# A change to a kernel

A Trainium2 kernel in raw Bass. Each change is traced through the code before it is run; then its result is given, and at the end why.

## The inputs

From the reference program:

~~~python
kernel_name = 'mk_dlrm_tower_d1_rec_r8_a581c6'
~~~

The reference program's inputs, by name, type and shape:

~~~text
r_dense_features: float32 [2048, 128]
ids: int32 [2048, 26]
tbl_0: float32 [1250, 128]
tbl_1: float32 [125000, 128]
tbl_2: float32 [12500, 128]
tbl_3: float32 [1250, 128]
tbl_4: float32 [1000, 128]
tbl_5: float32 [1250, 128]
tbl_6: float32 [1250, 128]
tbl_7: float32 [12500, 128]
tbl_8: float32 [1250, 128]
tbl_9: float32 [1000, 128]
tbl_10: float32 [1250, 128]
tbl_11: float32 [1000, 128]
tbl_12: float32 [1000, 128]
tbl_13: float32 [12500, 128]
tbl_14: float32 [1000, 128]
tbl_15: float32 [1250, 128]
tbl_16: float32 [1250, 128]
tbl_17: float32 [12500, 128]
tbl_18: float32 [12500, 128]
tbl_19: float32 [1250, 128]
tbl_20: float32 [1000, 128]
tbl_21: float32 [1000, 128]
tbl_22: float32 [1250, 128]
tbl_23: float32 [12500, 128]
tbl_24: float32 [12500, 128]
tbl_25: float32 [1000, 128]
W_top1: float32 [607, 512]
b_top1: float32 [512]
W_top2: float32 [512, 256]
b_top2: float32 [256]
W_top3: float32 [256, 1]
~~~

## The kernel

This version passes the check below. Parts that the changes do not touch are left out, as marked.

~~~python
from contextlib import ExitStack
import concourse.bass as bass
from concourse import mybir
BATCH, DIM = 2048, 128
ROWS = (1250, 125000, 12500, 1250, 1000, 1250, 1250, 12500, 1250, 1000, 1250, 1000, 1000, 12500, 1000, 1250,
# ... lines 6 to 12 stand in the diff
EVEN_ROWS = PART_ROWS // 16 * 16
VECTORS = FIELDS + 1
DENSE = VECTORS - 1
PAIRS = VECTORS * (VECTORS - 1) // 2
DELTAS = VECTORS // 2
TILE = 128
TILES = 2
CHUNK = TILES * TILE
CHUNKS = BATCH // CHUNK
# ... lines 22 to 27 stand in the diff
CHUNK_GROUPS = CHUNK // QUADS
# ... lines 29 to 55 stand in the diff
KTILES = PAIR_TILES + 1
MTILES1, MTILES2 = HIDDEN1 // 128, HIDDEN2 // 128
HALVES = 2
HALF = CHUNK // HALVES
# ... lines 60 to 62 left out
SLOT = QUADS * CHUNK_GROUPS
# ... lines 64 to 67 left out
def tile_batch(b):
    first = sum(BATCH_SIZES[:b])
    return range(first, first + BATCH_SIZES[b])
def batch_of_row(g):
# ... lines 72 to 79 stand in the diff
    scratch = [nc.dram_tensor(f"scratch{n}", (SLOTS, QUADS, CHUNK_GROUPS), fp32, kind="Internal").ap()
               for n in range(2)]
    with ExitStack() as ctx:
        def sb(name, shape, dt=fp32):
            return ctx.enter_context(nc.sbuf_tensor(name, shape, dt))
        def ps(name, shape):
            return ctx.enter_context(nc.psum_tensor(name, shape, fp32))
        def sem(name):
            return ctx.enter_context(nc.semaphore(name))
# ... lines 89 to 96 stand in the diff
        vectors = sb("vectors", [DIM, TILE_SLOTS * TILE, VECTORS])
        products = sb("products", [128, VECTORS, CHUNK_GROUPS])
        dense_sb = sb("dense_sb", [DIM, 2, CHUNK])
        features = sb("features", [128, KTILES, CHUNK])
        w1_sb = sb("w1_sb", [128, KTILES, HIDDEN1])
        w2_sb = sb("w2_sb", [128, MTILES1, HIDDEN2])
        w3_sb = sb("w3_sb", [128, MTILES2])
# ... lines 104 to 124 stand in the diff
        copied = mlp[:, :, :].rearrange("p a b -> p (a b)").rearrange("p (k d) -> p k d", d=DIM)
        row_of = ps("row_of", [128, BANK])
        ids_loaded = [sem(f"ids_loaded{n}") for n in range(2)]
# ... lines 128 to 133 stand in the diff
        rows_numbered = sem("rows_numbered")
        high_made = sem("high_made")
        table_copied = sem("table_copied")
        low_made = sem("low_made")
# ... lines 138 to 144 stand in the diff
        batch_kept = sem("batch_kept")
        step_ready = sem("step_ready")
        step_kept = sem("step_kept")
        scratch_written = sem("scratch_written")
        last_written = sem("last_written")
        pairs_loaded = sem("pairs_loaded")
        half_loaded = [sem(f"half_loaded{n}") for n in range(HALVES)]
        first_ready = sem("first_ready")
        first_kept = sem("first_kept")
        second_ready = sem("second_ready")
        second_kept = sem("second_kept")
# ... lines 156 to 170 stand in the diff
            for rows_, columns, slot in (
                ((0, VECTORS - 1), (0, VECTORS - 1), VECTORS * (WRAP - VECTORS + 1)),
                ((DELTAS + 1, VECTORS), (VECTORS - DELTAS, VECTORS), (VECTORS + 1) * (DELTAS + 1)),
            ):
                height, width = rows_[1] - rows_[0], columns[1] - columns[0]
                into = bass.AP(scratch[c % 2].tensor, slot * SLOT + at,
# ... lines 177 to 185 left out
        @block.sync
        def _(sp):
            def load_ids(n, tiles):
                sp.dma_start(ids_sb[:, tiles, :],
# ... lines 190 to 210 stand in the diff
                if c >= 2:
                    sp.wait_ge(dense_kept, c - 1)
                sp.dma_start(dense_sb[:, c % 2, :], dense[c * DIM:(c + 1) * DIM, :]).then_inc(dense_loaded[c % 2], 16)
            def write_products(c):
                sp.wait_ge(step_kept, (c + 1) * CHUNK_STEPS)
                if c >= 2:
                    sp.wait_ge(pairs_loaded, 16 * (c - 1))
                for q in range(QUADS):
                    write_quad(sp, c, q, scratch_written)
            def load_pairs(c):
                sp.wait_ge(scratch_written, 16 * SCRATCH_DMAS * (c + 1))
                if c:
                    sp.wait_ge(first_ready, MTILES1 * c)
                sp.dma_start(features[0:PAIR_ROWS, 0:PAIR_TILES, :],
                             scratch[c % 2][FIRST_SLOT:FIRST_SLOT + PAIRS, :, :]
                             .rearrange("(k p) q g -> p k (q g)", p=PAIR_ROWS)).then_inc(pairs_loaded, 16)
            def store_y(c):
                if c < 0:
                    return
                sp.wait_ge(y_kept, c + 1)
                for half in range(HALVES):
                    first = c * CHUNK + half * HALF
                    sp.dma_start(out[first:first + HALF, :].rearrange("b o -> o b"),
                                 hidden2[half * STRIP:half * STRIP + 1, 1, 0:HALF]).then_inc(out_written, 16)
            def write_last(half):
                sp.wait_ge(step_kept, LAST * CHUNK_STEPS + (half + 1) * TILE_STEPS)
# ... lines 237 to 240 left out
            def load_last(half):
                if half:
                    sp.wait_ge(scratch_written, 16 * (SCRATCH_DMAS * (LAST + 2) - QUAD_DMAS))
                    sp.wait_ge(last_written, 16 * QUAD_DMAS)
                else:
                    sp.wait_ge(scratch_written, 16 * SCRATCH_DMAS * (LAST + 1))
                    sp.wait_ge(first_ready, MTILES1 * LAST)
# ... lines 248 to 251 left out
            def store_last(half):
                first = LAST * CHUNK + half * HALF
                sp.wait_ge(y_kept, LAST + half + 1)
# ... lines 255 to 259 left out
            load_table(1)
            load_ids(1, slice(TILES, ALL_TILES))
            load_hot_ids(0, 1)
            load_table(2)
            load_table(3)
# ... lines 265 to 303 stand in the diff
            write_last(1)
            load_last(1)
            store_last(0)
            store_last(1)
            sp.wait_ge(out_written, 16 * HALVES * CHUNKS)
        @block.gpsimd
        def _(pool):
            nc.gpsimd.memset(identity[:, :], 0.0).then_inc(constants_made, 1)
            for n, parts in enumerate(KINDS):
                first = sum(KINDS[:n])
# ... lines 314 to 319 left out
            def gather(tile, b):
                last = tile * TILE_ROWS + tile_batch(b)[-1]
                if last >= RING:
                    pool.wait_ge(batch_ready, batch_of_row(last - RING) + 1)
                for v in tile_batch(b):
# ... lines 325 to 328 left out
                    ).then_inc(rows_loaded[tile % TILES * TILE_BATCHES + b], 16)
# ... lines 330 to 337 left out
        def _(pe):
            def turn(t, b):
                if t >= ALL_TILES:
                    return
                n = t * TILE_BATCHES + b
                batch = tile_batch(b)
                pe.wait_ge(rows_loaded[t % TILES * TILE_BATCHES + b], (t // TILES + 1) * 16 * len(batch))
                if n:
                    pe.wait_ge(batch_kept, n)
                for m, v in enumerate(batch):
# ... lines 348 to 375 stand in the diff
                for g in range(STEP_GROUPS):
                    at = of_tile(c * TILES + t) + (of_step * STEP_GROUPS + g) * QUADS
                    for q in range(QUADS):
                        one = vectors[:, at + q, :]
                        to = q * STRIP
                        last = nc.tensor.matmul(banks[to:to + VECTORS, s, g * VECTORS:(g + 1) * VECTORS],
                                                one, one, start=True, stop=True, tile_position=(0, to))
                last.then_inc(step_ready, 1)
            def first_layer(c, m):
# ... lines 385 to 396 left out
                for k in range(KTILES):
                    height = PAIR_ROWS if k < PAIR_TILES else DIM
                    last = nc.tensor.matmul(mlp[:, m % 2, 0:CHUNK], w1_sb[0:height, k, m * 128:(m + 1) * 128],
                                            features[0:height, k, :], start=(k == 0), stop=(k == KTILES - 1))
                last.then_inc(first_ready, 1)
            def second_layer(c, m):
                if c < 0:
                    return
                if m == 0:
                    pe.wait_ge(first_kept, MTILES1 * (c + 1))
                for k in range(MTILES1):
                    last = nc.tensor.matmul(mlp[:, m, 0:CHUNK], w2_sb[:, k, m * 128:(m + 1) * 128], hidden1[:, k, :],
                                            start=(k == 0), stop=(k == MTILES1 - 1))
                last.then_inc(second_ready, 1)
            def last_layer(c):
                if c < 0:
                    return
                for m in range(MTILES2):
                    pe.wait_ge(second_kept, MTILES2 * c + m + 1)
                    for half in range(HALVES):
                        to = half * STRIP
                        last = nc.tensor.matmul(mlp[to:to + 1, 0, 0:HALF], w3_sb[:, m:m + 1],
                                                hidden2[:, m, :].rearrange("d (q g) -> d q g", q=QUADS)[:, :, groups_of(half)],
                                                start=(m == 0), stop=(m == MTILES2 - 1),
                                                tile_position=(0, to))
                last.then_inc(y_ready, 1)
            def last_layers(half):
                firsts, seconds = MTILES1 * (LAST + half), MTILES2 * (LAST + half)
                for m in range(MTILES1):
# ... lines 426 to 433 left out
                    for k in range(KTILES):
                        height = PAIR_ROWS if k < PAIR_TILES else DIM
                        last = nc.tensor.matmul(mlp[:, m % 2, 0:HALF], w1_sb[0:height, k, m * 128:(m + 1) * 128],
                                                features[0:height, k, samples_of(half)],
                                                start=(k == 0), stop=(k == KTILES - 1))
                    last.then_inc(first_ready, 1)
                if half == 0:
                    pe.wait_ge(step_kept, CHUNKS * CHUNK_STEPS)
                else:
                    pe.wait_ge(second_kept, seconds)
                for k in range(MTILES1):
                    pe.wait_ge(first_kept, firsts + k + 1)
                    for m in range(MTILES2):
                        last = nc.tensor.matmul(banks[:, m, 0:HALF], w2_sb[:, k, m * 128:(m + 1) * 128],
                                                hidden1[:, k, samples_of(half)],
                                                start=(k == 0), stop=(k == MTILES1 - 1))
                        if k == MTILES1 - 1:
                            last.then_inc(second_ready, 1)
                if half:
                    pe.wait_ge(y_kept, LAST + half)
                for m in range(MTILES2):
                    pe.wait_ge(second_kept, seconds + m + 1)
                    last = nc.tensor.matmul(banks[0:1, MTILES2, 0:HALF], w3_sb[:, m:m + 1],
# ... lines 457 to 563 stand in the diff
        def _(dve):
# ... lines 565 to 596 stand in the diff
                else:
                    dve.wait_ge(low_made, HOT)
                dve.wait_ge(dense_loaded[c % 2], 16 * (c // 2 + 1))
                halves = 1 if c < LAST else HALVES
                nc.vector.tensor_copy(features[:, PAIR_TILES, :].rearrange("d (h q g) -> d h q g", h=halves, q=QUADS),
                                      dense_sb[:, c % 2, :].rearrange("d (h g q) -> d h q g", h=halves, q=QUADS))\
                    .then_inc(dense_kept, 1)
            dve.wait_ge(constants_made, CONSTANTS)
            nc.vector.tensor_copy(row_of[:, 0:sum(KINDS)], row_of_int[:, :]).then_inc(rows_numbered, 1)
            dve.wait_ge(rows_numbered, 1)
# ... lines 607 to 636 stand in the diff
                if h:
# ... lines 638 to 659 stand in the diff
                nc.scalar.activation(
                    vectors[:, at:at + TILE, batch[0]:batch[-1] + 1].rearrange("d s v -> d v s"),
                    moved[:, 0:len(batch) * TILE].rearrange("d (v s) -> d v s", s=TILE), ACT.Copy)\
                    .then_inc(batch_kept, 1)
            def keep_step(c, s):
                n = c * CHUNK_STEPS + s
                first = s * STEP_GROUPS
                if n == 0:
                    act.wait_ge(low_made, HOT)
                if s == 0 and c:
                    act.wait_ge(scratch_written, 16 * SCRATCH_DMAS * c)
                act.wait_ge(step_ready, n + 1)
                nc.scalar.activation(
                    products[0:PRODUCT_ROWS, ::-1, first:first + STEP_GROUPS].rearrange("p x g -> p g x"),
                    banks[0:PRODUCT_ROWS, s, 0:STEP_GROUPS * VECTORS]
                    .rearrange("p (g x) -> p g x", g=STEP_GROUPS),
                    ACT.Copy).then_inc(step_kept, 1)
            def keep_first(c, m):
                if c < 0:
# ... lines 679 to 684 stand in the diff
            def keep_second(c, m):
                if c < 0:
                    return
                if m == 0:
                    if c == 0:
                        act.wait_ge(weights_summed, 1)
                    else:
                        act.wait_ge(out_written, 16 * HALVES * c)
                act.wait_ge(second_ready, MTILES2 * c + m + 1)
                nc.scalar.activation(hidden2[:, m, :], mlp[:, m, 0:CHUNK], ACT.Relu, bias=b2_sb[:, m:m + 1])\
                    .then_inc(second_kept, 1)
            def keep_y(c):
                if c < 0:
                    return
                act.wait_ge(y_ready, c + 1)
                nc.scalar.activation(
                    hidden2[0:Y_ROWS, 1, 0:HALF].rearrange("o (g q) -> o q g", q=QUADS),
                    mlp[0:Y_ROWS, 0, 0:HALF].rearrange("o (q g) -> o q g", q=QUADS), ACT.Copy).then_inc(y_kept, 1)
            def keep_last(half):
# ... lines 704 to 713 left out
                for m in range(MTILES2):
                    act.wait_ge(second_ready, seconds + m + 1)
                    nc.scalar.activation(hidden2[:, m, samples], banks[:, m, 0:HALF], ACT.Relu,
                                         bias=b2_sb[:, m:m + 1]).then_inc(second_kept, 1)
                act.wait_ge(y_ready, LAST + half + 1)
# ... lines 719 to 847 stand in the diff
    at = {}
    for a in range(VECTORS):
        for b in range(a + 1, VECTORS):
            at[a, b] = DIM + len(at)
    reference = [f + 1 for f in GATHERED + ONE_HOT] + [0]
# ... lines 853 to 858 left out
def kernel(**inputs):
# ... lines 860 to 872 left out
    ids_of_field = declare("ids_of_field",
                           chunk_by_chunk(_np.asarray(inputs["ids"])[:, ONE_HOT]).reshape(CHUNKS, -1))
    tables = [declare(f"tbl_{f}", inputs[f"tbl_{f}"]) for f in range(FIELDS)]
# ... lines 876 to 883 left out
~~~

## The check

Each version is built for the chip and then run in the instruction-level simulator with its race detector on. The run must end, and the outputs must be finite and agree with the reference within bounds. A version can fail by a data race, a semaphore race, a deadlock, NaN or inf, wrong values, a read of memory that it has not written, or a refusal by the build. The simulator fills memory that was never written with NaN and refuses most reads of bytes that still belong to an earlier tile.

## Change 1, to the kernel above

~~~diff
--- before.py
+++ after.py
@@ -6,7 +6,7 @@
         1250, 12500, 12500, 1250, 1000, 1000, 1250, 12500, 12500, 1000)
 FIELDS = len(ROWS)
 SHORT, LONG = 1000, 1250
-LONGS = [f for f in range(FIELDS) if ROWS[f] == LONG][:2]
+LONGS = [f for f in range(FIELDS) if ROWS[f] == LONG][:1]
 ONE_HOT = [f for f in range(FIELDS) if ROWS[f] == SHORT] + LONGS
 GATHERED = [f for f in range(FIELDS) if f not in ONE_HOT]
 PART_ROWS = 125
@@ -22,6 +22,10 @@
 ALL_TILES = CHUNKS * TILES
 LAST = CHUNKS - 1
 BANK = 512
+SPAN = BANK
+SPAN_CHUNKS = SPAN // CHUNK
+SPAN_TILES = SPAN // TILE
+SPANS = BATCH // SPAN
 QUADS = 4
 STRIP = 32
 PRODUCT_ROWS = STRIP * (QUADS - 1) + VECTORS
@@ -29,27 +33,23 @@
 STEP_GROUPS = 16
 TILE_STEPS = TILE // QUADS // STEP_GROUPS
 CHUNK_STEPS = TILES * TILE_STEPS
-BATCH_SIZES = (4, 4, 4, 4)
+BATCH_SIZES = (4, 4, 3, 3, 3)
 TILE_ROWS = len(GATHERED)
 TILE_BATCHES = len(BATCH_SIZES)
 assert sum(BATCH_SIZES) == TILE_ROWS
 CHUNK_BATCHES = TILES * TILE_BATCHES
 RING = TILES * TILE_ROWS
-TILE_SLOTS = 3
-PAIR = BANK // CHUNK
+TILE_SLOTS = SPAN_TILES
 HOT = len(ONE_HOT)
-HOT_PAIRS = -(-HOT // PAIR)
-WIDTHS = [min(PAIR, HOT - PAIR * j) for j in range(HOT_PAIRS)]
-PARTS = [ROWS[ONE_HOT[PAIR * j]] // PART_ROWS for j in range(HOT_PAIRS)]
-FIRST_PART = [sum(WIDTHS[n] * PARTS[n] for n in range(j)) for j in range(HOT_PAIRS + 1)]
-FIRST_MASK = [sum(PARTS[:j]) for j in range(HOT_PAIRS + 1)]
-MASKS = FIRST_MASK[-1]
+PARTS = [ROWS[f] // PART_ROWS for f in ONE_HOT]
+FIRST_PART = [sum(PARTS[:h]) for h in range(HOT + 1)]
+MASKS = FIRST_PART[-1]
 COPIED_PARTS = 2 * BANK // DIM
 MASK_RING = 8
 ID_RING = 5
 BANKS = 4
 assert CHUNK_STEPS == BANKS
-KINDS = [ROWS[SHORT_] // PART_ROWS for SHORT_ in (ONE_HOT[0], ONE_HOT[-1])]
+KINDS = sorted(set(PARTS))
 HIDDEN1, HIDDEN2 = 512, 256
 PAIR_TILES = 3
 PAIR_ROWS = PAIRS // PAIR_TILES
@@ -72,8 +72,7 @@
     tile, v = divmod(g, TILE_ROWS)
     return tile * TILE_BATCHES + max(b for b in range(TILE_BATCHES) if tile_batch(b)[0] <= v)
 def part_of(h, k):
-    j, m = divmod(h, PAIR)
-    return FIRST_PART[j] + m * PARTS[j] + k
+    return FIRST_PART[h] + k
 def build(nc, dense, ids, ids_of_field, tables, w1, b1, w2, b2, w3, out):
     fp32, fp32r, int32 = mybir.dt.float32, mybir.dt.float32r, mybir.dt.int32
     ALU, ACT = mybir.AluOpType, mybir.ActivationFunctionType
@@ -89,8 +88,8 @@
         identity = sb("identity", [128, 128])
         row_of_int = sb("row_of_int", [128, sum(KINDS)], int32)
         ids_sb = sb("ids_sb", [TILE, ALL_TILES, FIELDS], int32)
-        hot_ids = sb("hot_ids", [128, ID_RING, PAIR * CHUNK], int32)
-        masks = sb("masks", [PART_ROWS, MASK_RING, PAIR * CHUNK], fp32r)
+        hot_ids = sb("hot_ids", [128, ID_RING, SPAN], int32)
+        masks = sb("masks", [PART_ROWS, MASK_RING, SPAN], fp32r)
         high = sb("high", [PART_ROWS, FIRST_PART[-1], DIM], fp32r)
         low = sb("low", [PART_ROWS, FIRST_PART[-1], DIM], fp32r)
         rows = sb("rows", [TILE, RING, DIM])
@@ -104,21 +103,21 @@
         b1_sb = sb("b1_sb", [128, MTILES1])
         b2_sb = sb("b2_sb", [128, MTILES2])
         hidden1 = sb("hidden1", [128, MTILES1, CHUNK])
-        table_sb = sb("table_sb", [128, PARTS[0] * DIM])
         hidden2 = sb("hidden2", [128, MTILES2, CHUNK])
         w1_again = hidden2[:, :, :].rearrange("p m n -> p (m n)")
-        spare = ((vectors[:, 2 * TILE:3 * TILE, :].rearrange("p s v -> p (s v)"), (0, 1, 8)),
-                 (table_sb, (2,)),
-                 (products[:, :, :].rearrange("p x g -> p (x g)"), (9,)),
+        LAST_TILE_TABLES = (0, 1, 2)
+        FIRST_LAYER_TABLES = (4, 5)
+        spare = ((vectors[:, 3 * TILE:4 * TILE, :].rearrange("p s v -> p (s v)"), LAST_TILE_TABLES),
+                 (products[:, :, :].rearrange("p x g -> p (x g)"), (8,)),
                  (w2_sb[:, :, :].rearrange("p k n -> p (k n)"), (3,)),
-                 (w1_sb[:, :, :].rearrange("p k n -> p (k n)"), (4, 5)),
+                 (w1_sb[:, :, :].rearrange("p k n -> p (k n)"), FIRST_LAYER_TABLES),
                  (features[:, :, :].rearrange("p k n -> p (k n)"), (6,)),
                  (hidden1[:, :, :].rearrange("p k n -> p (k n)"), (7,)))
         def stage(h):
             for place, hs in spare:
                 if h in hs:
-                    at = sum(PARTS[before // PAIR] for before in hs[:hs.index(h)]) * DIM
-                    return place[:, at:at + PARTS[h // PAIR] * DIM].rearrange("p (k d) -> p k d", d=DIM)
+                    at = sum(PARTS[before] for before in hs[:hs.index(h)]) * DIM
+                    return place[:, at:at + PARTS[h] * DIM].rearrange("p (k d) -> p k d", d=DIM)
         moved = ps("moved", [128, BANK])
         banks = ps("banks", [128, BANKS, BANK])
         mlp = ps("mlp", [128, 2, BANK])
@@ -128,6 +127,7 @@
         hot_ids_loaded = [sem(f"hot_ids_loaded{n}") for n in range(ID_RING)]
         dense_loaded = [sem(f"dense_loaded{n}") for n in range(2)]
         table_loaded = [sem(f"table_loaded{n}") for n in range(HOT)]
+        first_loaded = sem("first_loaded")
         weights_loaded = sem("weights_loaded")
         constants_made = sem("constants_made")
         rows_loaded = [sem(f"rows_loaded{b}") for b in range(CHUNK_BATCHES)]
@@ -138,7 +138,7 @@
         weights_summed = sem("weights_summed")
         mask_made = sem("mask_made")
         mask_used = sem("mask_used")
-        pair_kept = sem("pair_kept")
+        field_kept = sem("field_kept")
         dense_placed = sem("dense_placed")
         dense_kept = sem("dense_kept")
         batch_ready = sem("batch_ready")
@@ -156,15 +156,13 @@
         y_ready = sem("y_ready")
         y_kept = sem("y_kept")
         out_written = sem("out_written")
-        WEIGHTS = 7
+        FIRST_WEIGHTS = 3
+        WEIGHTS = 4
         CONSTANTS = 4
         def of_tile(t):
             return t % TILE_SLOTS * TILE
-        def of_chunk(c, v, count):
-            first, second = of_tile(TILES * c), of_tile(TILES * c + 1)
-            whole = vectors[:, first:first + 1, v:v + 1]
-            return bass.AP(whole.tensor, whole.offset,
-                           [list(whole.ap[0]), [1, count], [(second - first) * VECTORS, TILES], [VECTORS, TILE]])
+        def of_chunk(c):
+            return slice(of_tile(TILES * c), of_tile(TILES * c) + CHUNK)
         def write_quad(engine, c, q, written, half=None):
             groups = slice(0, CHUNK_GROUPS) if half is None else groups_of(half)
             at = q * CHUNK_GROUPS if half is None else half * HALF + q * HALF_GROUPS
@@ -190,21 +188,22 @@
                              ids[tiles.start * TILE:tiles.stop * TILE, :].rearrange("(t p) f -> p t f", p=TILE))\
                     .then_inc(ids_loaded[n], 16)
             def load_table(h):
-                table, parts = tables[ONE_HOT[h]], PARTS[h // PAIR]
+                table, parts = tables[ONE_HOT[h]], PARTS[h]
                 for p in (slice(0, EVEN_ROWS), slice(EVEN_ROWS, PART_ROWS)):
                     sp.dma_start(stage(h)[p, :, :],
                                  table[p.start * parts:p.stop * parts, :].rearrange("(p k) d -> p k d", k=parts))\
                         .then_inc(table_loaded[h], 16)
-            def load_hot_ids(c, j):
-                n = c * HOT_PAIRS + j
-                if c >= CHUNKS:
-                    return
+            def load_hot_ids(i, h):
+                if i >= SPANS:
+                    return
+                n = i * HOT + h
                 if n >= ID_RING:
-                    c_, j_ = divmod(n - ID_RING, HOT_PAIRS)
-                    sp.wait_ge(mask_made, c_ * MASKS + FIRST_MASK[j_ + 1])
-                first, size = j * PAIR * CHUNK, WIDTHS[j] * CHUNK
-                sp.dma_start(hot_ids[:, n % ID_RING, 0:size],
-                             ids_of_field[c:c + 1, first:first + size].broadcast_to([128, size])).then_inc(hot_ids_loaded[n % ID_RING], 16)
+                    i_, h_ = divmod(n - ID_RING, HOT)
+                    sp.wait_ge(mask_made, i_ * MASKS + FIRST_PART[h_ + 1])
+                of_span = bass.AP(ids_of_field.tensor, i * SPAN_CHUNKS * HOT * CHUNK + h * CHUNK,
+                                  [[0, 128], [HOT * CHUNK, SPAN_CHUNKS], [1, CHUNK]])
+                sp.dma_start(hot_ids[:, n % ID_RING, :].rearrange("p (c n) -> p c n", n=CHUNK), of_span)\
+                    .then_inc(hot_ids_loaded[n % ID_RING], 16)
             def load_dense(c):
                 if c >= CHUNKS:
                     return
@@ -265,39 +264,54 @@
             load_hot_ids(0, 2)
             load_table(4)
             load_table(5)
-            load_dense(0)
+            load_hot_ids(0, 3)
             load_table(6)
             load_table(7)
-            load_hot_ids(0, 3)
+            load_hot_ids(0, 4)
             load_table(8)
-            load_hot_ids(0, 4)
-            load_table(9)
-            sp.wait_ge(low_made, HOT)
+            load_dense(0)
+            load_dense(1)
+            load_hot_ids(0, 5)
+            load_hot_ids(0, 6)
+            sp.wait_ge(low_made, FIRST_LAYER_TABLES[-1] + 1)
             for into, source in (
                 (w1_sb[0:PAIR_ROWS, 0:PAIR_TILES, :], w1[0:PAIRS, :].rearrange("(k p) n -> p k n", p=PAIR_ROWS)),
                 (w1_sb[:, PAIR_TILES, :], w1[PAIRS:PAIRS + DIM, :]),
                 (w1_again, w1[PAIRS + DIM:PAIRS + 2 * DIM, :]),
+            ):
+                sp.dma_start(into, source).then_inc(first_loaded, 16)
+            load_hot_ids(0, 7)
+            load_hot_ids(0, 8)
+            for into, source in (
                 (w2_sb[:, :, :], w2.rearrange("(k p) n -> p k n", p=128)),
                 (w3_sb[:, :], w3),
                 (b1_sb[:, :], b1),
                 (b2_sb[:, :], b2),
             ):
                 sp.dma_start(into, source).then_inc(weights_loaded, 16)
-            load_dense(1)
-            for j in range(HOT_PAIRS):
-                load_hot_ids(1, j)
-            def chunk(i):
-                write_products(i - 1)
-                load_pairs(i - 1)
-                load_hot_ids(i + 1, 0)
-                load_hot_ids(i + 1, 1)
-                load_dense(i + 1)
-                store_y(i - 2)
-                load_hot_ids(i + 1, 2)
-                load_hot_ids(i + 1, 3)
-                load_hot_ids(i + 1, 4)
-            for i in range(1, CHUNKS):
-                chunk(i)
+            for h in range(ID_RING):
+                load_hot_ids(1, h)
+            def first_half(i):
+                c = SPAN_CHUNKS * i
+                write_products(c)
+                store_y(c - 1)
+                load_pairs(c)
+            def second_half(i):
+                c = SPAN_CHUNKS * i + 1
+                write_products(c)
+                load_hot_ids(i + 1, 5)
+                load_pairs(c)
+                store_y(c - 1)
+                load_dense(c + 1)
+                load_dense(c + 2)
+                for h in range(6, HOT):
+                    load_hot_ids(i + 1, h)
+                for h in range(ID_RING):
+                    load_hot_ids(i + 2, h)
+            for i in range(SPANS - 1):
+                first_half(i)
+                second_half(i)
+            first_half(SPANS - 1)
             write_last(0)
             load_last(0)
             store_y(LAST - 1)
@@ -348,28 +362,29 @@
                     last = nc.tensor.transpose(moved[:, m * TILE:(m + 1) * TILE],
                                                rows[:, (t * TILE_ROWS + v) % RING, :], identity[:, :])
                 last.then_inc(batch_ready, 1)
-            def look_up(c, j):
-                if c == 0:
-                    pe.wait_ge(low_made, PAIR * j + WIDTHS[j])
-                elif j < BANKS:
-                    pe.wait_ge(step_kept, (c - 1) * CHUNK_STEPS + j + 1)
-                if j >= BANKS:
-                    pe.wait_ge(pair_kept, c * HOT_PAIRS + j - BANKS + 1)
-                for k in range(PARTS[j]):
-                    mask = c * MASKS + FIRST_MASK[j] + k
+            def look_up(i, h):
+                if i == 0:
+                    pe.wait_ge(low_made, h + 1)
+                elif h < BANKS:
+                    pe.wait_ge(step_kept, (SPAN_CHUNKS * i - 1) * CHUNK_STEPS + h + 1)
+                if h >= BANKS:
+                    pe.wait_ge(field_kept, i * HOT + h - BANKS + 1)
+                for k in range(PARTS[h]):
+                    mask = i * MASKS + FIRST_PART[h] + k
                     pe.wait_ge(mask_made, mask + 1)
-                    for m in range(WIDTHS[j]):
-                        for part in (high, low):
-                            last = nc.tensor.matmul(banks[:, j % BANKS, m * CHUNK:(m + 1) * CHUNK], part[:, part_of(j * PAIR + m, k), :],
-                                                    masks[:, mask % MASK_RING, m * CHUNK:(m + 1) * CHUNK],
-                                                    start=(part is high and m == 0 and k == 0),
-                                                    stop=(part is low and m == WIDTHS[j] - 1 and k == PARTS[j] - 1))
+                    for part in (high, low):
+                        last = nc.tensor.matmul(banks[:, h % BANKS, :], part[:, part_of(h, k), :],
+                                                masks[:, mask % MASK_RING, :],
+                                                start=(part is high and k == 0),
+                                                stop=(part is low and k == PARTS[h] - 1))
                     last.then_inc(mask_used, 1)
             def multiply(c, s):
                 if s == 0:
                     pe.wait_ge(batch_kept, c * CHUNK_BATCHES + TILE_BATCHES)
-                    pe.wait_ge(pair_kept, (c + 1) * HOT_PAIRS)
+                    pe.wait_ge(field_kept, (c // SPAN_CHUNKS + 1) * HOT)
                     pe.wait_ge(dense_placed, c + 1)
+                if c % SPAN_CHUNKS:
+                    pe.wait_ge(step_kept, (c - 1) * CHUNK_STEPS + s + 1)
                 if s == TILE_STEPS:
                     pe.wait_ge(batch_kept, (c + 1) * CHUNK_BATCHES)
                 t, of_step = divmod(s, TILE_STEPS)
@@ -457,107 +472,69 @@
                                             hidden2[:, m, samples_of(half)],
                                             start=(m == 0), stop=(m == MTILES2 - 1))
                 last.then_inc(y_ready, 1)
-            def first_chunk():
-                look_up(0, 0)
-                turn(0, 0)
-                look_up(0, 1)
-                turn(0, 1)
-                look_up(0, 2)
-                turn(0, 2)
-                look_up(0, 3)
-                turn(0, 3)
-                turn(1, 0)
-                look_up(0, 4)
-                turn(1, 1)
-                multiply(0, 0)
-                turn(1, 2)
-                multiply(0, 1)
-                turn(1, 3)
-                multiply(0, 2)
-                multiply(0, 3)
-            def second_chunk():
-                look_up(1, 0)
-                turn(2, 0)
-                look_up(1, 1)
-                turn(2, 1)
-                look_up(1, 2)
-                turn(2, 2)
-                look_up(1, 3)
-                turn(2, 3)
-                look_up(1, 4)
-                first_layer(0, 0)
-                turn(3, 0)
-                multiply(1, 0)
-                first_layer(0, 1)
-                turn(3, 1)
-                multiply(1, 1)
-                first_layer(0, 2)
-                turn(3, 2)
-                first_layer(0, 3)
-                second_layer(0, 0)
-                turn(3, 3)
-                second_layer(0, 1)
-                multiply(1, 2)
-                turn(4, 0)
-                multiply(1, 3)
-                turn(4, 1)
-            def chunk(i):
-                a_now, b_now, a_next = TILES * i, TILES * i + 1, TILES * (i + 1)
+            def look_ups(i):
+                a, b, before = SPAN_TILES * i, SPAN_TILES * i + 1, SPAN_CHUNKS * i - 1
                 look_up(i, 0)
-                turn(a_now, 2)
-                last_layer(i - 2)
+                turn(a, 0)
+                last_layer(before - 1)
                 look_up(i, 1)
-                turn(a_now, 3)
+                turn(a, 1)
                 look_up(i, 2)
-                turn(b_now, 0)
+                turn(a, 2)
                 look_up(i, 3)
+                turn(a, 3)
                 look_up(i, 4)
-                turn(b_now, 1)
-                first_layer(i - 1, 0)
-                multiply(i, 0)
-                first_layer(i - 1, 1)
-                multiply(i, 1)
-                turn(b_now, 2)
-                first_layer(i - 1, 2)
-                turn(b_now, 3)
-                first_layer(i - 1, 3)
-                multiply(i, 2)
-                turn(a_next, 0)
-                second_layer(i - 1, 0)
-                multiply(i, 3)
-                turn(a_next, 1)
-                second_layer(i - 1, 1)
-            def last_chunk():
-                a_now, b_now = TILES * LAST, TILES * LAST + 1
-                look_up(LAST, 0)
-                turn(a_now, 2)
-                last_layer(LAST - 2)
-                look_up(LAST, 1)
-                turn(a_now, 3)
-                look_up(LAST, 2)
-                turn(b_now, 0)
-                look_up(LAST, 3)
-                look_up(LAST, 4)
-                turn(b_now, 1)
-                first_layer(LAST - 1, 0)
-                multiply(LAST, 0)
-                first_layer(LAST - 1, 1)
-                multiply(LAST, 1)
-                turn(b_now, 2)
-                first_layer(LAST - 1, 2)
-                turn(b_now, 3)
-                first_layer(LAST - 1, 3)
-                multiply(LAST, 2)
-                second_layer(LAST - 1, 0)
-                multiply(LAST, 3)
-                second_layer(LAST - 1, 1)
-                last_layer(LAST - 1)
+                turn(a, 4)
+                first_layer(before, 0)
+                look_up(i, 5)
+                turn(b, 0)
+                first_layer(before, 1)
+                look_up(i, 6)
+                turn(b, 1)
+                first_layer(before, 2)
+                look_up(i, 7)
+                turn(b, 2)
+                first_layer(before, 3)
+                turn(b, 3)
+                look_up(i, 8)
+                turn(b, 4)
+                second_layer(before, 0)
+                second_layer(before, 1)
+            def products_of_first(i):
+                c, a = SPAN_CHUNKS * i, SPAN_TILES * i + 2
+                multiply(c, 0)
+                multiply(c, 1)
+                turn(a, 0)
+                last_layer(c - 1)
+                multiply(c, 2)
+                turn(a, 1)
+                multiply(c, 3)
+                turn(a, 2)
+            def products_of_second(i):
+                c, a, b = SPAN_CHUNKS * i + 1, SPAN_TILES * i + 2, SPAN_TILES * i + 3
+                turn(a, 3)
+                turn(a, 4)
+                multiply(c, 0)
+                multiply(c, 1)
+                turn(b, 0)
+                turn(b, 1)
+                first_layer(c - 1, 0)
+                turn(b, 2)
+                first_layer(c - 1, 1)
+                first_layer(c - 1, 2)
+                turn(b, 3)
+                first_layer(c - 1, 3)
+                second_layer(c - 1, 0)
+                second_layer(c - 1, 1)
+                turn(b, 4)
+                multiply(c, 2)
+                multiply(c, 3)
             pe.wait_ge(constants_made, CONSTANTS)
-            first_chunk()
-            second_chunk()
-            for i in range(2, LAST):
-                chunk(i)
-            last_chunk()
+            for i in range(SPANS):
+                look_ups(i)
+                products_of_first(i)
+                products_of_second(i)
+            last_layer(LAST - 1)
             for half in range(HALVES):
                 last_layers(half)
         @block.vector
@@ -565,32 +542,30 @@
             def split(h):
                 dve.wait_ge(high_made, h + 1)
                 dve.wait_ge(table_copied, h + 1)
-                for first, last, whole in ((0, COPIED_PARTS, copied), (COPIED_PARTS, PARTS[h // PAIR], stage(h))):
+                for first, last, whole in ((0, COPIED_PARTS, copied), (COPIED_PARTS, PARTS[h], stage(h))):
                     if first < last:
                         p = slice(part_of(h, first), part_of(h, last))
                         done = nc.vector.tensor_tensor(low[:, p, :], whole[0:PART_ROWS, first:last, :],
                                                        high[:, p, :].bitcast(fp32), ALU.subtract)
                 done.then_inc(low_made, 1)
-            def make_masks(c, j, ks=None):
-                n = c * HOT_PAIRS + j
+            def make_masks(i, h, ks=None):
+                n = i * HOT + h
                 dve.wait_ge(hot_ids_loaded[n % ID_RING], 16 * (n // ID_RING + 1))
-                for k in ks or range(PARTS[j]):
-                    mask = c * MASKS + FIRST_MASK[j] + k
+                for k in ks or range(PARTS[h]):
+                    mask = i * MASKS + FIRST_PART[h] + k
                     if mask >= MASK_RING:
                         dve.wait_ge(mask_used, mask + 1 - MASK_RING)
-                    row = sum(KINDS[:KINDS.index(PARTS[j])]) + k
-                    size = WIDTHS[j] * CHUNK
-                    nc.vector.tensor_tensor(masks[:, mask % MASK_RING, 0:size],
-                                            hot_ids[0:PART_ROWS, n % ID_RING, 0:size],
-                                            row_of[0:PART_ROWS, row:row + 1].broadcast_to([PART_ROWS, size]),
+                    row = sum(KINDS[:KINDS.index(PARTS[h])]) + k
+                    nc.vector.tensor_tensor(masks[:, mask % MASK_RING, :], hot_ids[0:PART_ROWS, n % ID_RING, :],
+                                            row_of[0:PART_ROWS, row:row + 1].broadcast_to([PART_ROWS, SPAN]),
                                             ALU.is_equal).then_inc(mask_made, 1)
             def place_dense(c):
-                if c >= 1:
-                    dve.wait_ge(step_ready, c * CHUNK_STEPS)
+                if c >= SPAN_CHUNKS:
+                    dve.wait_ge(step_ready, (c - SPAN_CHUNKS + 1) * CHUNK_STEPS)
+                else:
+                    dve.wait_ge(low_made, LAST_TILE_TABLES[-1] + 1)
                 dve.wait_ge(dense_loaded[c % 2], 16 * (c // 2 + 1))
-                nc.vector.tensor_copy(of_chunk(c, DENSE, 1),
-                                      dense_sb[:, c % 2, :].rearrange("d (v t s) -> d v t s", v=1, t=TILES))\
-                    .then_inc(dense_placed, 1)
+                nc.vector.tensor_copy(vectors[:, of_chunk(c), DENSE], dense_sb[:, c % 2, :]).then_inc(dense_placed, 1)
             def keep_dense(c):
                 if c:
                     dve.wait_ge(first_ready, MTILES1 * c)
@@ -607,30 +582,34 @@
             make_masks(0, 0)
             split(0)
             split(1)
-            split(2)
-            for j in range(1, HOT_PAIRS):
-                make_masks(0, j, range(0, 4))
-                split(PAIR * j + 1)
-                make_masks(0, j, range(4, PARTS[j]))
-                if j < HOT_PAIRS - 1:
-                    split(PAIR * j + 2)
+            for h in range(1, HOT):
+                make_masks(0, h, range(0, 4))
+                if h + 1 < HOT:
+                    split(h + 1)
+                make_masks(0, h, range(4, PARTS[h]))
             place_dense(0)
-            dve.wait_ge(weights_loaded, 16 * WEIGHTS)
+            place_dense(1)
+            keep_dense(0)
+            dve.wait_ge(first_loaded, 16 * FIRST_WEIGHTS)
             nc.vector.tensor_tensor(w1_sb[:, PAIR_TILES, :], w1_sb[:, PAIR_TILES, :], w1_again[:, :],
                                     ALU.add).then_inc(weights_summed, 1)
-            for i in range(1, CHUNKS):
+            for i in range(1, SPANS):
+                c = SPAN_CHUNKS * i
                 make_masks(i, 0)
-                place_dense(i)
+                keep_dense(c - 1)
                 make_masks(i, 1)
-                keep_dense(i - 1)
-                for j in range(2, HOT_PAIRS):
-                    make_masks(i, j)
-            keep_dense(CHUNKS - 1)
+                place_dense(c)
+                make_masks(i, 2)
+                place_dense(c + 1)
+                for h in range(3, HOT):
+                    make_masks(i, h)
+                keep_dense(c)
+            keep_dense(LAST)
         @block.scalar
         def _(act):
             def round_table(h):
                 act.wait_ge(table_loaded[h], 32)
-                p = slice(part_of(h, 0), part_of(h, PARTS[h // PAIR]))
+                p = slice(part_of(h, 0), part_of(h, PARTS[h]))
                 nc.scalar.activation(high[:, p, :], stage(h)[0:PART_ROWS, :, :], ACT.Copy).then_inc(high_made, 1)
             def copy_table(h):
                 act.wait_ge(table_loaded[h], 32)
@@ -638,22 +617,20 @@
                     act.wait_ge(low_made, h)
                 nc.scalar.activation(copied[0:PART_ROWS, :, :], stage(h)[0:PART_ROWS, 0:COPIED_PARTS, :], ACT.Copy)\
                     .then_inc(table_copied, 1)
-            def keep_pair(c, j):
-                if j == 0 and c >= 1:
-                    act.wait_ge(step_ready, c * CHUNK_STEPS)
-                act.wait_ge(mask_used, c * MASKS + FIRST_MASK[j + 1])
-                nc.scalar.activation(of_chunk(c, TILE_ROWS + j * PAIR, WIDTHS[j]),
-                                     banks[:, j % BANKS, 0:WIDTHS[j] * CHUNK]
-                                     .rearrange("d (v t s) -> d v t s", v=WIDTHS[j], t=TILES), ACT.Copy)\
-                    .then_inc(pair_kept, 1)
+            def keep_field(i, h):
+                if h == 0 and i:
+                    act.wait_ge(step_ready, i * SPAN_CHUNKS * CHUNK_STEPS)
+                if h == 0 and i == 0:
+                    act.wait_ge(low_made, LAST_TILE_TABLES[-1] + 1)
+                act.wait_ge(mask_used, i * MASKS + FIRST_PART[h + 1])
+                nc.scalar.activation(vectors[:, :, TILE_ROWS + h], banks[:, h % BANKS, :], ACT.Copy)\
+                    .then_inc(field_kept, 1)
             def keep_batch(t, b):
                 if t >= ALL_TILES:
                     return
                 n = t * TILE_BATCHES + b
                 batch = tile_batch(b)
                 at = of_tile(t)
-                if b == 0 and t == TILE_SLOTS - 1:
-                    act.wait_ge(low_made, HOT)
                 if b == 0 and t >= TILE_SLOTS:
                     act.wait_ge(step_ready, (t - TILE_SLOTS + 1) * TILE_STEPS)
                 act.wait_ge(batch_ready, n + 1)
@@ -679,6 +656,8 @@
                     return
                 if m == 0 and c:
                     act.wait_ge(second_ready, MTILES2 * c)
+                if m == 0 and c == 0:
+                    act.wait_ge(weights_loaded, 16 * WEIGHTS)
                 act.wait_ge(first_ready, MTILES1 * c + m + 1)
                 nc.scalar.activation(hidden1[:, m, :], mlp[:, m % 2, 0:CHUNK], ACT.Relu, bias=b1_sb[:, m:m + 1])\
                     .then_inc(first_kept, 1)
@@ -719,129 +698,110 @@
                 nc.scalar.activation(
                     hidden2[0:1, 1, samples].rearrange("o (g q) -> o q g", q=QUADS),
                     banks[0:1, MTILES2, 0:HALF].rearrange("o (q g) -> o q g", q=QUADS), ACT.Copy).then_inc(y_kept, 1)
-            def first_chunk():
+            def first_look_ups():
                 copy_table(0)
                 round_table(0)
                 round_table(1)
                 copy_table(1)
                 round_table(2)
                 copy_table(2)
+                keep_field(0, 0)
+                keep_batch(0, 0)
                 round_table(3)
                 copy_table(3)
-                keep_pair(0, 0)
-                keep_batch(0, 0)
+                keep_field(0, 1)
+                keep_batch(0, 1)
                 round_table(4)
                 copy_table(4)
+                keep_field(0, 2)
+                keep_batch(0, 2)
                 round_table(5)
                 copy_table(5)
-                keep_pair(0, 1)
-                keep_batch(0, 1)
+                keep_field(0, 3)
+                keep_batch(0, 3)
                 round_table(6)
                 copy_table(6)
+                keep_field(0, 4)
+                keep_batch(0, 4)
                 round_table(7)
                 copy_table(7)
-                keep_pair(0, 2)
-                keep_batch(0, 2)
+                keep_field(0, 5)
+                keep_batch(1, 0)
                 round_table(8)
                 copy_table(8)
-                round_table(9)
-                copy_table(9)
-                keep_pair(0, 3)
-                keep_batch(0, 3)
-                keep_batch(1, 0)
-                keep_pair(0, 4)
+                keep_field(0, 6)
                 keep_batch(1, 1)
-                keep_step(0, 0)
+                keep_field(0, 7)
                 keep_batch(1, 2)
-                keep_step(0, 1)
                 keep_batch(1, 3)
-                keep_step(0, 2)
-                keep_step(0, 3)
-            def second_chunk():
-                keep_pair(1, 0)
-                keep_batch(2, 0)
-                keep_pair(1, 1)
-                keep_batch(2, 1)
-                keep_pair(1, 2)
-                keep_batch(2, 2)
-                keep_pair(1, 3)
-                keep_batch(2, 3)
-                keep_pair(1, 4)
-                keep_first(0, 0)
-                keep_batch(3, 0)
-                keep_step(1, 0)
-                keep_first(0, 1)
-                keep_batch(3, 1)
-                keep_step(1, 1)
-                keep_first(0, 2)
-                keep_batch(3, 2)
-                keep_first(0, 3)
-                keep_second(0, 0)
-                keep_batch(3, 3)
-                keep_second(0, 1)
-                keep_step(1, 2)
-                keep_batch(4, 0)
-                keep_step(1, 3)
-                keep_batch(4, 1)
-            def chunk(i):
-                a_now, b_now, a_next = TILES * i, TILES * i + 1, TILES * (i + 1)
-                keep_pair(i, 0)
-                keep_batch(a_now, 2)
-                keep_y(i - 2)
-                keep_pair(i, 1)
-                keep_batch(a_now, 3)
-                keep_pair(i, 2)
-                keep_batch(b_now, 0)
-                keep_pair(i, 3)
-                keep_pair(i, 4)
-                keep_batch(b_now, 1)
-                keep_first(i - 1, 0)
-                keep_step(i, 0)
-                keep_first(i - 1, 1)
-                keep_step(i, 1)
-                keep_batch(b_now, 2)
-                keep_first(i - 1, 2)
-                keep_batch(b_now, 3)
-                keep_first(i - 1, 3)
-                keep_step(i, 2)
-                keep_batch(a_next, 0)
-                keep_second(i - 1, 0)
-                keep_step(i, 3)
-                keep_batch(a_next, 1)
-                keep_second(i - 1, 1)
-            def last_chunk():
-                a_now, b_now = TILES * LAST, TILES * LAST + 1
-                keep_pair(LAST, 0)
-                keep_batch(a_now, 2)
-                keep_y(LAST - 2)
-                keep_pair(LAST, 1)
-                keep_batch(a_now, 3)
-                keep_pair(LAST, 2)
-                keep_batch(b_now, 0)
-                keep_pair(LAST, 3)
-                keep_pair(LAST, 4)
-                keep_batch(b_now, 1)
-                keep_first(LAST - 1, 0)
-                keep_step(LAST, 0)
-                keep_first(LAST - 1, 1)
-                keep_step(LAST, 1)
-                keep_batch(b_now, 2)
-                keep_first(LAST - 1, 2)
-                keep_batch(b_now, 3)
-                keep_first(LAST - 1, 3)
-                keep_step(LAST, 2)
-                keep_second(LAST - 1, 0)
-                keep_step(LAST, 3)
-                keep_second(LAST - 1, 1)
-                keep_y(LAST - 1)
-            first_chunk()
-            act.wait_ge(weights_loaded, 16 * WEIGHTS)
-            second_chunk()
-            for i in range(2, LAST):
-                chunk(i)
-            last_chunk()
+                keep_field(0, 8)
+                keep_batch(1, 4)
+            def look_ups(i):
+                a, b, before = SPAN_TILES * i, SPAN_TILES * i + 1, SPAN_CHUNKS * i - 1
+                keep_field(i, 0)
+                keep_batch(a, 0)
+                keep_y(before - 1)
+                keep_field(i, 1)
+                keep_batch(a, 1)
+                keep_field(i, 2)
+                keep_batch(a, 2)
+                keep_field(i, 3)
+                keep_batch(a, 3)
+                keep_field(i, 4)
+                keep_batch(a, 4)
+                keep_first(before, 0)
+                keep_field(i, 5)
+                keep_batch(b, 0)
+                keep_first(before, 1)
+                keep_field(i, 6)
+                keep_batch(b, 1)
+                keep_first(before, 2)
+                keep_field(i, 7)
+                keep_batch(b, 2)
+                keep_first(before, 3)
+                keep_batch(b, 3)
+                keep_field(i, 8)
+                keep_batch(b, 4)
+                keep_second(before, 0)
+                keep_second(before, 1)
+            def products_of_first(i):
+                c, a = SPAN_CHUNKS * i, SPAN_TILES * i + 2
+                keep_step(c, 0)
+                keep_step(c, 1)
+                keep_batch(a, 0)
+                keep_y(c - 1)
+                keep_step(c, 2)
+                keep_batch(a, 1)
+                keep_step(c, 3)
+                keep_batch(a, 2)
+            def products_of_second(i):
+                c, a, b = SPAN_CHUNKS * i + 1, SPAN_TILES * i + 2, SPAN_TILES * i + 3
+                keep_batch(a, 3)
+                keep_batch(a, 4)
+                keep_step(c, 0)
+                keep_step(c, 1)
+                keep_batch(b, 0)
+                keep_batch(b, 1)
+                keep_first(c - 1, 0)
+                keep_batch(b, 2)
+                keep_first(c - 1, 1)
+                keep_first(c - 1, 2)
+                keep_batch(b, 3)
+                keep_first(c - 1, 3)
+                keep_second(c - 1, 0)
+                keep_second(c - 1, 1)
+                keep_batch(b, 4)
+                keep_step(c, 2)
+                keep_step(c, 3)
+            first_look_ups()
+            for i in range(SPANS):
+                if i:
+                    look_ups(i)
+                products_of_first(i)
+                products_of_second(i)
             act.wait_ge(step_kept, CHUNKS * CHUNK_STEPS)
             write_quad(act, LAST, QUADS - 1, last_written, 1)
+            keep_y(LAST - 1)
             for half in range(HALVES):
                 keep_last(half)
 def _w1_order():
~~~

### Trace

1. The diff, hunk by hunk.
- Constants: one LONG field moves to the gathered set; SPAN = 512 columns; five batches of 4, 4, 3, 3, 3; `TILE_SLOTS = 4`; PARTS per field.
- `part_of`, shapes of `hot_ids` and `masks`, the `spare` staging map, `table_sb` removed.
- Semaphores: `first_loaded` new, `field_kept` for `pair_kept`; weights split 3 + 4.
- `of_chunk` becomes a slice.
- SP: hot-id loads per span and field, table and weight order, `first_half` and `second_half`.
- PE: `look_up` per field over a whole bank, a `multiply` wait, new schedules.
- DVE: masks per span, `place_dense` waits, new loop.
- ACT: `keep_field`, `keep_batch`, a `weights_loaded` wait in `keep_first`, new schedules, `keep_y(LAST - 1)` moved past `write_quad`.

2. Constants. ROWS holds eight 1000s, so HOT = 9, GATHERED = 17 = 4+4+3+3+3. PARTS are eight 8s and a 10, MASKS = 74, KINDS = [8, 10], so `row_of_int` stays 18 wide. SPANS = 4, RING = 34. Columns 0..16 are gathered, 17..25 looked up, 26 is dense: all 27 get a writer.

3. Does SBUF fit? Bytes per partition: identity 512, row_of_int 72, ids 1664, hot_ids 10240, masks 16384, high and low 37888 each, rows 17408, vectors 55296, products 6912, dense 2048, features 4096, w1 8192, w2 4096, w3 and biases 32, hidden1 4096, hidden2 2048. The sum is 208872. The Trainium skill gives about 208 KiB usable; about 3900 remain. PSUM: 1+4+2+1 = 8 banks.

4. Staging. Three tables of 1024 elements need 3072 of slot 3's 3456. Table 8 needs 1280 of products' 1728. Tables 3, 6, 7 fill 1024 each; 4 and 5 fill w1's 2048. Who overwrites too soon? Slot 3: ACT's first write is `keep_field(0, 0)`, behind `low_made` 3, and `place_dense` waits the same. Products: `keep_step` waits `low_made` 9. w1 and w2: SP waits `low_made` 6, covering tables 3..5. Features: `keep_dense(0)` waits `low_made` HOT. Each is closed by a printed wait.

5. Start-up deadlock? ACT `copy_table(h)` waits `low_made` h. Split(2) sits behind masks 8..11, needing `mask_used` 1..4, which `look_up(0, 0)` supplies with `low_made` 1. Then `keep_field(0, 0)` passes, `keep_batch(0, 0)` frees `moved` for `turn(0, 1)`. Middle: `copy_table(5)` needs split(4), after masks 24..27, needing `mask_used` 20 from `look_up(0, 2)`, whose predecessor `turn(0, 1)` needs `batch_kept` 1. End: `copy_table(8)` needs split(7), after masks 48..51, needing 44 from `look_up(0, 5)`. All earlier on their queues.

6. SP start. Load (0,5) waits `mask_made` 8, (0,6) waits 16. All tables are already queued. `low_made` 6 needs only masks through part of field 4, whose ids are loaded. Then (0,7) waits 24, (0,8) 32. Loads (1,0)..(1,4), n = 9..13, wait up to `mask_made` 74, which needs only ids through (0,8). Each slot n % 5 has its own semaphore, and the reload waits for the masks that read the slot, so no two loads mix.

7. Ids address. Offset `i*2*9*256 + h*256`, pattern [0,128],[2304,2],[1,256]: two chunks of field h, matching the former field-major row `first = j * PAIR * CHUNK`. The largest element is 3*4608+2048+2304+255 = 18431, the last of 8*2304. Column order c*256+n equals the slot order `of_tile`, since spans begin at slot 0.

8. PSUM banks. `look_up(i, h)` for h < 4 waits `step_kept` (2i-1)*4+h+1: i=1, h=0 gives 5, chunk 1's bank 0. For h >= 4 `field_kept` covers bank reuse. Even chunks wait `field_kept` 9(i+1); odd chunks wait step s of the previous chunk. One field's output is 512 fp32, one bank; high k=0 starts and low on the last k stops. No group is open twice in a bank.

9. Vectors reuse. `keep_field(1, 0)` waits `step_ready` 8, `keep_batch(4, 0)` waits 2, `place_dense(2)` waits 4, `place_dense(7)` waits 24: each is the previous occupant's last multiply.

10. Weights. DVE formerly waited all seven; now only three before `weights_summed`. Does PE read w2 unordered? `keep_first(0, 0)` waits `weights_loaded` 64 before `first_kept`; `second_layer` waits `first_kept` 4, and w3 follows through `second_kept`. b1 and b2 are read by ACT after the same wait. Closed. `hidden2` as `w1_again` is guarded by `weights_summed` in `keep_second`.

11. Could `second_half(0)` starve? Load (1,5) waits masks (1,0), 82, needing `mask_used` 74: span 0 only. `load_pairs(1)` waits `first_ready` 4. `store_y(0)` waits `keep_y(0)`, after `keep_field(1, 0)` and `keep_batch(4, 0)`: ids (1,0) are in. `load_dense(3)` waits `dense_kept` 2, DVE's `keep_dense(1)`, after `make_masks(1, 0)` and `first_ready` 4. Then (1,6)..(1,8) wait masks (1,1)..(1,3), between which `place_dense(2)` and `place_dense(3)` find their loads issued. Loads (2,0)..(2,4) wait up to `mask_made` 148, needing `mask_used` 140, hence `look_up(1, 8)` on PE, behind `first_layer(1, *)`: its pairs and dense are already issued. `keep_second(1)` needs `out_written` 32, already stored. No cycle.

12. `first_half(1)`: `store_y(1)` waits `keep_y(1)`, from `last_layer(1)` in `products_of_first(1)`; then `keep_second(2)` needs `out_written` 64, later in `products_of_second(1)`. PE and ACT lists agree in order in both halves. The MLP order stays first(c), second(c), last(c), first(c+1). `pairs_loaded` cannot mix two loads: `load_pairs(c)` waits `first_ready` 4c.

13. Guard for `first_layer(-1, m)`: those opening lines are left out, so the verdict cannot rest on a fault there; `second_layer`, `last_layer`, `keep_first`, `keep_second` and `keep_y` print theirs.

14. End. SP: `first_half(3)` handles chunk 6; `write_last(0)` waits `step_kept` 30, `load_last(0)` waits `first_ready` 28, supplied by `first_layer(6, *)` in `products_of_second(3)`. PE runs `last_layer(6)` after it; ACT's `write_quad` needs only its own `step_kept` 32, and `keep_y(6)` follows, feeding `store_y(6)`. ACT's overwrite of scratch 1 follows `first_ready` for chunk 6, later than chunk 5's pairs. `load_dense(7)` is issued in `second_half(2)`, loads for span 4 return.

15. Weighing. The riskiest new access is the overwrite of slot 3 by `keep_field(0, 0)`, closed by `low_made` 3; next is the delayed weights load, closed by `keep_first`'s wait. The new SP order was followed without a cycle. The forecast is a pass, with residual risk in the omitted lines.

Verdict before the run: it passes the check (chance of passing: 82 in 100).

### Result

The version passed the check.

## Why change 1 passed

A near version deadlocked:

~~~text
DeadlockException: Deadlock detected!
simulate(): machine quiescent with 42 timeline(s) still parked — deadlock:
  core 0 I-140: parked on SemWait { wait: SyncWait { sync_type: semaphore, id: 136, ant_name: Some("mask_made"), wait_mode: sem_ge_imm, wait_value: Some(106), wait_reg: None }, receive_overhead_ns: 0 }
  core 0 I-2195: parked on SemWait { wait: SyncWait { sync_type: semaphore, id: 136, ant_name: Some("mask_made"), wait_mode: sem_ge_imm, wait_value: Some(99), wait_reg: None }, receive_overhead_ns: 29 }
~~~

From that version to this one:

~~~diff
--- before.py
+++ after.py
@@ -304,7 +304,7 @@
                 store_y(c - 1)
                 load_dense(c + 1)
+                load_dense(c + 2)
                 for h in range(6, HOT):
                     load_hot_ids(i + 1, h)
-                load_dense(c + 2)
                 for h in range(ID_RING):
                     load_hot_ids(i + 2, h)
~~~

The place that could most easily have broken is the SP queue in `second_half`. The line that keeps it right is `load_dense(c + 2)`, issued before `for h in range(6, HOT):`.

For i = 1 the DVE order is `make_masks(i, 2)`, `place_dense(c + 1)`, then the masks of field 3. `place_dense(3)` needs `dense_loaded[1]` at 32, which only `load_dense(3)` supplies. In the passing version that load waits for `dense_kept` 2. `keep_dense(1)` gives it after `make_masks(1, 0)` and `first_ready` 4, neither of which needs anything later on SP.

The near version queued it behind `load_hot_ids(1, 8)`, n = 17, which reuses the slot of (1, 3) and waits for `mask_made` 74 + 32 = 106. The DVE stopped at 74 + 24 = 98. The message shows waits for 106 and for 99. The second value fits PE's `look_up(1, 3)` at k = 0, mask 98.

So SP waits for masks that DVE makes only after a load standing behind SP's own wait. The message does not name DVE's parked wait; that link is likely, and follows from the code. The deciding rule comes from the code: an instruction issued after a blocked wait on one queue cannot satisfy a wait that the blocked one depends on.

The trace in hindsight. The forecast was right. Step 11 decided it: it places `load_dense(3)` behind `dense_kept` 2, then says that between masks (1,1) and (1,3) `place_dense(2)` and `place_dense(3)` "find their loads issued". That is exactly what the near version lost. Recounted, its 82, 74, 148 and 140 hold, as do the 208872 bytes of step 3 and the values of steps 5, 6, 8 and 9. 

Step 15 names the slot 3 overwrite as riskiest, whereas the near run shows a failure in the SP order, which it lists only as followed. Step 13 rested on left-out lines, the opening of `first_layer`; the result settles that doubt, and the space question of step 3, for the simulator and build. A run on a chip: not run.

To carry over. When loads are reordered on one in-order queue, check for each load whether a wait queued ahead of it needs work that the consumer does only after that load arrives. Compare the queue's order with the consumer's loop, with real semaphore values.
